# A change to a kernel

A Trainium2 kernel in Tile. Each change is traced through the code before it is run; then its result is given, and at the end why.

## The inputs

From the reference program:

~~~python
kernel_name = 'mk_decoder_preln_d2_seqx_r8_1c85c8'
~~~

The reference program's inputs, by name, type and shape:

~~~text
x: float32 [16, 128, 256]
ctx_2048: float32 [16, 128, 256]
mask_1xSxS2_ff0: float32 [1, 128, 128]
L0_attn_W_Q: float32 [16, 256, 128]
L0_attn_W_K: float32 [16, 256, 128]
L0_attn_W_V: float32 [16, 256, 128]
L0_attn_W_O: float32 [16, 128, 256]
L0_attn_b_Q: float32 [16, 128]
L0_attn_b_K: float32 [16, 128]
L0_attn_b_V: float32 [16, 128]
L0_attn_b_O: float32 [256]
L0_xattn_time_decay: float32 [256]
L0_xattn_time_first: float32 [256]
L0_ffn_router_w: float32 [16, 256]
L0_ffn_w_gate: float32 [16, 256, 176]
L0_ffn_w_up: float32 [16, 256, 176]
L0_ffn_w_down: float32 [16, 176, 256]
L0_ffn_sh_gate: float32 [256, 704]
L0_ffn_sh_up: float32 [256, 704]
L0_ffn_sh_down: float32 [704, 256]
L0_ffn_sh_gate_w: float32 [256, 1]
L1_attn_g_q: float32 [256]
L1_attn_Wq: float32 [256, 256]
L1_attn_bq: float32 [256]
L1_attn_g_kv: float32 [256]
L1_attn_Wkv: float32 [256, 512]
L1_attn_bkv: float32 [512]
L1_attn_g_head: float32 [16]
L1_attn_Wo: float32 [256, 256]
L1_attn_bo: float32 [256]
L1_xattn_Wq: float32 [256, 2048]
L1_xattn_bq: float32 [2048]
L1_xattn_Wk: float32 [256, 512]
L1_xattn_bk: float32 [512]
L1_xattn_Wv: float32 [256, 512]
L1_xattn_bv: float32 [512]
L1_xattn_Wo: float32 [2048, 256]
L1_xattn_qn_w: float32 [128]
L1_xattn_kn_w: float32 [128]
L1_ffn_w_gate: float32 [832, 256]
L1_ffn_w_up: float32 [832, 256]
L1_ffn_w_down: float32 [256, 832]
~~~

## The kernel

This version passes the check below. Parts that the changes do not touch are left out, as marked.

~~~python
import math
from contextlib import ExitStack
import concourse.bass as bass
import concourse.tile as tile
from concourse import mybir
from concourse.masks import make_identity
from concourse._compat import with_exitstack
F32 = mybir.dt.float32
BF16 = mybir.dt.bfloat16
I32 = mybir.dt.int32
AF = mybir.ActivationFunctionType
ALU = mybir.AluOpType
AX = mybir.AxisListType
PSUM = bass.MemoryType.PSUM
P = 128
B = 16
S = 128
D = 256
NK = D // P
G = 4
NG = B // G
GT = G * S
H = 16
DH = 128
HD1 = 16
NKV = 4
E = 16
TOPK = 4
IMOE = 176
HR, HO = IMOE - P, P // 2
WE = 2 * P + HO + HR
CAP = B * S
ROWS = E * CAP
NTILES = B * TOPK + E - 1
ISH = 704
SHJ = (ISH + P - 1) // P
IFF = 832
FFJ = (IFF + P - 1) // P
LN_EPS = 1e-5
ATT_EPS = 1.1920928955078125e-07
RMS_EPS = 1e-6
Q_EPS = 1e-5
IGNORE = -100000.0
NEG = -1e38
MAGIC = 12582912.0
RSQ = 1.0 / math.sqrt(DH)
@with_exitstack
def decoder(ctx, tc, a, out):
    nc = tc.nc
    V, A, PE, GP = nc.vector, nc.scalar, nc.tensor, nc.gpsimd
    const = ctx.enter_context(tc.tile_pool(name="const", bufs=1))
    pools, accstack = {}, ExitStack()
    ctx.enter_context(accstack)
    def openacc():
        pools["acc"] = accstack.enter_context(tc.tile_pool(name="acc", bufs=1, space=PSUM, reuse_waits="tile"))
    openacc()
    def ps4(name, pool="main"):
        return pools[pool].tile([P, 4, P], F32, tag="ps", name=name)
    def ps1(name, pool="main"):
        return pools[pool].tile([P, 512], F32, tag="ps", name=name)
    def vector_load(name, shape, pool=const, eng=nc.scalar):
        t = pool.tile(list(shape), F32, tag=name, name=name)
        eng.dma_start(t, a[name])
        return t
    xg = [const.tile([P, G, D], F32, tag=f"x{g}", name=f"x{g}") for g in range(NG)]
    xt = [xg[b // G][:, b % G, :] for b in range(B)]
    def load_x(g, ts=(0, G)):
        lo, hi = ts
        nc.sync.dma_start(xg[g][:, lo:hi], a["x"][g * G + lo : g * G + hi].rearrange("t s d -> s t d"))
# ... lines 70 to 72 left out
    w0 = w0stack.enter_context(tc.tile_pool(name="w0", bufs=1, reuse_waits="tile"))
    wq = w0.tile([P, NK, H, DH], F32, name="wq")
    wk = w0.tile([P, NK, H, DH], F32, name="wk")
    wv = w0.tile([P, NK, H, DH], F32, name="wv")
    wo = w0.tile([P, H, D], F32, name="wo")
# ... lines 78 to 82 left out
        hs = slice(4 * r, 4 * r + 4)
# ... lines 84 to 89 left out
    ident = const.tile([P, P], F32, name="ident")
    make_identity(nc, ident)
    ident_b = const.tile([P, P], BF16, name="ident_b")
    GP.tensor_copy(ident_b, ident)
    ones = const.tile([P, P], F32, name="ones")
    V.memset(ones, 1.0)
    zeros_b = const.tile([1, 2 * D], BF16, name="zeros_b")
    V.memset(zeros_b, 0.0)
    mhalf = const.tile([P, 2 * H], F32, name="mhalf")
    GP.memset(mhalf, -0.5)
    ET, SPE = mybir.EngineType.PE, mybir.EngineType.SP
    tdecay = vector_load("L0_xattn_time_decay", [P, NK])
    tfirst = vector_load("L0_xattn_time_first", [P, NK])
    def power(v, n):
        power.last = GP.tensor_tensor(v, v, mhalf[:, :n], ALU.pow).ins
    def norm_stats(pool, g, n=G):
        st = pool.tile([P, G, 6], F32, tag="bnst", name="bnst")
        mv = pool.tile([P, G, 2], F32, tag="bnmv", name="bnmv")
        r = pool.tile([P, G], F32, tag="rstd", name="rstd")
        for t in range(G):
            V.bn_stats(st[:, t, :], xt[g * G + t])
            V.bn_aggr(mv[:, t, :], st[:, t, :])
            if (t + 1) % n == 0:
                ts = slice(t + 1 - n, t + 1)
                V.tensor_scalar_add(r[:, ts], mv[:, ts, 1], LN_EPS)
                power(r[:, ts], n)
        return mv, r
    def norm_rows(pool, g, mv, scale):
        hs = []
        for t in range(G):
            h = pool.tile([P, D], F32, tag="hrow", name="hrow", bufs=G)
            V.tensor_scalar(h, xt[g * G + t], mv[:, t, 0:1], scale[:, t : t + 1], ALU.subtract, ALU.mult)
            hs.append(h)
        return hs
    def norm_T(hs, dst, psum):
        pts = [ps4("lnT", psum) for _ in range(NK)]
        for t in range(G):
            for k in range(NK):
                PE.transpose(pts[k][:, t, :], hs[t][:, k * P : (k + 1) * P], ident)
        for k in range(NK):
            nc.any.tensor_copy(dst(k), pts[k])
    def by_tiles(hT, k):
        return hT[:, k, :].rearrange("p (t s) -> p t s", t=G)
    def rows_accumulator(name):
        return pools["acc"].tile([P, G, D], F32, tag="acc", name=name)
    def heads_out(acc, t, zT, w, h0, last):
        for i in range(4):
            ins = PE.matmul(
                acc[:, t, :], zT[:, i, :], w[:, h0 + i, :], start=h0 == 0 and i == 0 and t % 2 == 0,
                stop=last and i == 3, skip_group_check=True,
            )
        return ins.ins
    def last_dim(v, n):
        return v.unsqueeze(len(v.shape)).to_broadcast(list(v.shape) + [n])
    def softmax(pool, sc, p):
        nmax = pool.tile([P, 4], F32, tag="nmax", name="nmax", bufs=3)
        softmax.last = V.tensor_reduce(nmax, sc, AX.X, ALU.max, negate=True).ins
        rs = pool.tile([P, 4], F32, tag="rsum", name="rsum", bufs=4)
        for i in range(4):
            A.activation(p[:, i, :], sc[:, i, :], AF.Exp, bias=nmax[:, i : i + 1], accum_out=rs[:, i : i + 1])
        return rs
    def normalised(p, rs):
        V.reciprocal(rs, rs)
        V.tensor_tensor(p, p, last_dim(rs, S), ALU.mult)
    def heads_T(pool, p):
        pt = ps4("pT")
        for i in range(4):
            PE.transpose(pt[:, i, :], p[:, i, :], ident)
        pT = pool.tile([P, 4, S], F32, tag="probT", name="probT", bufs=2)
        nc.any.tensor_copy(pT, pt)
        return pT
    def pipeline(n, stages):
        for step in range(n + max(lag for _, lag in stages)):
            for f, lag in stages:
                if 0 <= step - lag < n:
                    f(step - lag)
    NQ = H // 4
    def place(u):
        return u // (NQ * G), u // G % NQ, u % G
    SP = S + 1
    rt = ctx.enter_context(tc.tile_pool(name="rt", bufs=1, side="right", reuse_waits="tile"))
    wkvstack = ExitStack()
    wkp = wkvstack.enter_context(tc.tile_pool(name="wkv", bufs=1, side="right", reuse_waits="tile"))
    def flat(v):
        return v.rearrange("p t s -> p (t s)")
    wpad = []
    def wkv_setup():
        wneg = wkp.tile([P, NK], F32, name="wneg")
        A.activation(wneg, tdecay, AF.Exp)
        V.tensor_scalar_mul(wneg, wneg, -1.0)
        for k in range(NK):
            w = wkp.tile([P, G, SP], F32, tag=f"wpad{k}", name=f"wpad{k}")
            GP.tensor_copy(w, last_dim(wneg[:, k : k + 1], SP).to_broadcast([P, G, SP]))
            GP.memset(w[:, :, 0:1], NEG)
            wpad.append(w)
        return wneg
    behind = []
    UNIT, SMALL = 15, 3
    def take(steps, credit, unit=UNIT):
        credit += unit
        while steps and credit > 0:
            cost = next(steps[0], None)
            if cost is None:
                steps.pop(0)
            else:
                credit -= cost
        return min(credit, 0)
    def wkv(g, psum):
# ... lines 198 to 202 left out
        kp = [wkp.tile([P, G, SP], F32, tag=f"kp{k}", name=f"kp{k}") for k in range(NK)]
        yield 3
        hs = norm_rows(wkp, g, mv, rstd)
# ... lines 206 to 209 left out
        for k in range(NK):
            def padded(tag, first):
                r = wkp.tile([P, G, SP], F32, tag=tag, name=tag)
                if first is not None:
                    GP.memset(r[:, :, 0:1], first)
                return r, r[:, :, :S], r[:, :, 1:]
            def plain(tag):
                return wkp.tile([P, G, S], F32, tag=tag, name=tag)
# ... lines 218 to 267 left out
    dram = ctx.enter_context(tc.tile_pool(name="dram", bufs=1, space=bass.MemoryType.DRAM))
    hs = dram.tile([ROWS, D], F32, name="hs")
    idx = rt.tile([P, B, TOPK], I32, name="idx")
    wts = rt.tile([P, B, TOPK], F32, name="wts")
    sg = rt.tile([P, B], F32, name="sg")
    upto = rt.tile([P, B + 1, E], F32, name="upto")
# ... lines 274 to 276 left out
    def some_scatters(n, after=None):
        for f, t, k in scatters[:n]:
            with tc.issue_after(after) if after else ExitStack():
                f(t, k)
        del scatters[:n]
    def route_setup():
        rw = wkp.tile([P, NK, E + 1], F32, name="rw")
        nc.scalar.dma_start(rw, a["L0_ffn_router"].rearrange("(k p) e -> p k e", p=P))
        notfirst = wkp.tile([P, G, E], F32, name="notfirst")
        GP.memset(notfirst, 1.0)
        GP.memset(notfirst[:, :, 0:1], 0.0)
        before = wkp.tile([P, P], BF16, name="before")
# ... lines 289 to 292 left out
        ones_b = wkp.tile([P, P], BF16, name="ones_b")
        GP.memset(ones_b, 1.0)
        kth = wkp.tile([P, TOPK], F32, name="kth")
        for k in range(TOPK):
            GP.memset(kth[:, k : k + 1], float(k + 1))
        first = wkp.tile([P, E], F32, name="first")
        GP.iota(first, pattern=[[CAP, E]], base=0, channel_multiplier=0, allow_small_or_imprecise_dtypes=True)
        GP.memset(upto[:, 0, :], 0.0)
        rc.update(rw=rw, notfirst=notfirst, before=before, ones_b=ones_b, kth=kth, first=first)
        pid = rt.tile([P, 1], F32, name="pid")
        GP.iota(pid, pattern=[[0, 1]], base=0, channel_multiplier=1, allow_small_or_imprecise_dtypes=True)
        jrow = rt.tile([P, P], F32, name="jrow")
        GP.iota(jrow, pattern=[[1, P]], base=0, channel_multiplier=0, allow_small_or_imprecise_dtypes=True)
        vals = rt.tile([P, 2, 2], F32, name="vals")
        start_ = rt.tile([P, 1], F32, name="start")
# ... lines 308 to 312 left out
        onehot = rt.tile([P, 2, E], F32, name="onehot")
        tie = rt.tile([P, 2], F32, name="tie")
# ... lines 315 to 318 left out
        rc.update(jrow=jrow, vals=vals, start=start_, onehot=onehot, tie=tie)
        zero = wkp.tile([P, 2 * D], F32, name="zero")
# ... lines 321 to 326 left out
    def route(g, psum):
# ... lines 328 to 330 left out
        def small(tag, shape, dt=F32):
            return wkp.tile(list(shape), dt, tag=tag, name=tag)
        tiles = slice(g * G, (g + 1) * G)
        mv, rstd = norm_stats(wkp, g)
        hg = rt.tile([P, G, D], F32, tag="hg", name="hg")
# ... lines 336 to 339 left out
        hT = rt.tile([P, NK, GT], F32, tag=f"hT{g}", name=f"hT{g}")
# ... lines 341 to 344 left out
        plg = pools[psum].tile([P, G, 32], F32, tag="ps", name="plg")
# ... lines 346 to 380 left out
        def count(src):
            V.tensor_tensor_scan(
                rank.rearrange("p t e -> p (t e)"), rc["notfirst"].rearrange("p t e -> p (t e)"),
                src.rearrange("p t e -> p (t e)"), 0.0, ALU.mult, ALU.add,
            )
# ... lines 386 to 403 left out
        pc = pools[psum].tile([P, 2, G, E], F32, tag="ps", name="pcnt")
# ... lines 405 to 419 left out
        both = small("both", [P, G, TOPK, E])
        def over_k(v):
            return v.unsqueeze(2).to_broadcast([P, G, TOPK, E])
# ... lines 423 to 432 left out
        def scatter(t, k):
            b = g * G + t
            ins = GP.indirect_dma_start(
                hs[:, :], bass.IndirectOffsetOnAxis(ap=idx[:, b, k : k + 1], axis=0), hg[:, t, :], None,
            ).ins
            tc.declare_no_dep(ins, group="hs", reason="no two tokens of an expert have one place")
            tc.add_to_no_dep_group("hs", ins)
# ... lines 440 to 443 left out
    def wkv_and_route(g, psum):
        yield from wkv(g, psum)
        yield from route(g, psum)
    psum0 = ExitStack()
    for name, n in (("main", 4), ("side", 2)):
        pools[name] = psum0.enter_context(tc.tile_pool(name=f"ps_{name}", bufs=n, space=PSUM, reuse_waits="tile"))
    with tc.tile_pool(name="l0", bufs=2, reuse_waits="tile") as wk0:
        hTs, qTs, kTs, live, accs, norms = {}, {}, {}, {}, {}, {}
        side, last_pool, credit = [], [], [0]
        bo_row = wk0.tile([P, D], F32, name="bo_row", bufs=1)
        def bias_rows():
            pb = ps1("pbo", "side")
            for k in range(NK):
                PE.transpose(pb[:, k * P : (k + 1) * P], bO[:, k : k + 1].to_broadcast([P, P]), ident)
            V.tensor_copy(bo_row, pb[:, :D])
        def norm0(g, part):
            if part == 0:
                norms[g] = norm_stats(wk0, g, G if g else G // 2)
            elif part == 1:
                norms[g] = norm_rows(wk0, g, *norms[g])
            else:
                hTs[g] = wk0.tile([P, NK, GT], F32, tag="hT", name="hT")
                norm_T(norms.pop(g), lambda k: by_tiles(hTs[g], k), "side")
        def add_bias(g):
            GP.tensor_tensor(xg[g], xg[g], bo_row.unsqueeze(1).to_broadcast([P, G, D]), ALU.add)
        def project(g, hq, i):
            h = 4 * hq + i
            for w, bias, dst, tag in ((wq, bQ, qTs, "qT"), (wk, bK, kTs, "kT")):
                pj = ps1("proj")
                for k in range(NK):
                    PE.matmul(pj, w[:, k, h, :], hTs[g][:, k, :], start=k == 0, stop=k == NK - 1)
                r = wk0.tile([P, GT], F32, tag=tag, name=tag, bufs=8)
                A.activation(r, pj, AF.Identity, bias=bias[:, h : h + 1])
                dst[g, hq, i] = r
        def scores(u):
# ... lines 479 to 483 left out
            sc = wk0.tile([P, 4, S], F32, tag="sc", name="sc", bufs=3)
# ... lines 485 to 495 left out
            v = wk0.tile([P, 4, DH], F32, tag="v", name="v", bufs=4)
# ... lines 497 to 499 left out
        def ahead(u):
            g, hq, t = place(u)
            if hq == NQ - 2 and t < 3 and g + 1 < NG:
                with tc.issue_after(softmax.last):
                    norm0(g + 1, t)
            if hq == 0 and t == 2:
                add_bias(g)
            if (u // G + 1) < NG * NQ:
                project(*place(u + G)[:2], t)
        def turn(u):
            p, v = live[u]
            live[u] = heads_T(wk0, p), v
        def values(u):
            g, hq, t = place(u)
            pT, v = live.pop(u)
            pz = ps4("z")
            for i in range(4):
                PE.matmul(pz[:, i, :], v[:, i, :], pT[:, i, :], start=True, stop=True)
            zT = wk0.tile([P, 4, S], F32, tag="zT", name="zT", bufs=2)
            V.tensor_tensor(zT, pz, last_dim(bV[:, 4 * hq : 4 * hq + 4], S), ALU.add)
            live[u] = zT
        def project_out(u):
            g, hq, t = place(u)
            if u + 4 >= NG * NQ * G:
                between(u + 4)
            if hq == 0 and t == 0:
                accs[g] = rows_accumulator("acc_l0")
            behind[:] = [heads_out(accs[g], t, live.pop(u), wo, 4 * hq, hq == NQ - 1)]
            if hq == NQ - 1 and t % 2 == 1:
                x = xg[g][:, t - 1 : t + 1, :]
                V.tensor_tensor(x, x, accs[g][:, t - 1 : t + 1, :], ALU.add)
                if t == G - 1:
                    side.append(wkv_and_route(g, "side" if g + 1 < NG else "main"))
        def between(u):
            some_scatters(2 if u < NG * NQ * G - 4 else 4, last_pool[0])
            with tc.issue_after(softmax.last):
                credit[0] = take(side, credit[0], 20)
        for part in range(3):
# ... lines 538 to 552 left out
    tps = psum1.enter_context(tc.tile_pool(name="tps", bufs=4, space=PSUM, reuse_waits="tile"))
    for name, n, bufs in (("acc", "acc1", 1), ("main", "ps1", 2)):
        pools[name] = psum2.enter_context(
            tc.tile_pool(name=n, bufs=bufs, space=PSUM, side="right", reuse_waits="tile")
        )
    qp = ctx.enter_context(tc.tile_pool(name="ternary", bufs=1, reuse_waits="tile"))
    moestack = ExitStack()
    shstack = ExitStack()
    mp = moestack.enter_context(tc.tile_pool(name="moe", bufs=3, reuse_waits="tile"))
    shp = shstack.enter_context(tc.tile_pool(name="shared", bufs=1, reuse_waits="tile"))
    wsh = shp.tile([P, 2 * NK * ISH + SHJ * D], F32, name="wsh")
    wsg = wsh[:, : NK * ISH].rearrange("p (k i) -> p k i", k=NK)
    wsu = wsh[:, NK * ISH : 2 * NK * ISH].rearrange("p (k i) -> p k i", k=NK)
    wsd = wsh[:, 2 * NK * ISH :].rearrange("p (j d) -> p j d", d=D)
    nc.sync.dma_start(wsg, a["L0_ffn_sh_gate"].rearrange("(k p) i -> p k i", p=P))
    nc.sync.dma_start(wsu, a["L0_ffn_sh_up"].rearrange("(k p) i -> p k i", p=P))
    nfull, HP, HT = ISH // P, P // 2, GT // 2
    assert ISH - nfull * P == HP
    nc.sync.dma_start(wsd[:, :nfull, :], a["L0_ffn_sh_down"][: nfull * P, :].rearrange("(j p) d -> p j d", p=P))
    for c in range(2):
        nc.sync.dma_start(wsd[c * HP : (c + 1) * HP, nfull, :], a["L0_ffn_sh_down"][nfull * P :, :])
    wd = mp.tile([P, E, 2, D], F32, name="wd", bufs=1)
    wdown = a["L0_ffn_w_down"].rearrange("e p d -> p e d")
    nc.sync.dma_start(wd[:, :, 0, :], wdown[:P])
    nc.sync.dma_start(wd[:HR, :, 1, :], wdown[P:])
    acts, saccs, last_pe = {}, {}, []
    def sh_hidden(u):
        g, j = divmod(u, SHJ)
        cols = slice(j * P, min((j + 1) * P, ISH))
        n = GT if j < nfull else HT
        pg, pu = tps.tile([P, GT], F32, tag="t", name="pg"), tps.tile([P, GT], F32, tag="t", name="pu")
        for w, d in ((wsg, pg), (wsu, pu)):
            for k in range(NK):
                for c in range(GT // n):
                    ins = PE.matmul(
                        d[c * HP : c * HP + cols.stop - cols.start, :n], w[:, k, cols],
                        routed_T[g][:, k, c * n : (c + 1) * n], start=k == 0, stop=k == NK - 1,
                    )
        last_pe[:] = [ins.ins]
        s = shp.tile([P, GT], F32, tag="silu", name="silu", bufs=2)
        A.activation(s[:, :n], pg[:, :n], AF.Silu)
        act = shp.tile([P, GT], F32, tag="act", name="act", bufs=3)
        sh_hidden.last = V.tensor_tensor(act[:, :n], s[:, :n], pu[:, :n], ALU.mult).ins
        acts[u] = act
    def sh_down(u):
        g, j = divmod(u, SHJ)
        if j == 0:
            saccs[g] = rows_accumulator("acc_sh")
        acc, act = saccs[g], acts.pop(u)
        for t in range(G) if j < nfull else (0, 2, 1, 3):
            r, at = (slice(0, P), t) if j < nfull else (slice(t // 2 * HP, (t // 2 + 1) * HP), t % 2)
            with tc.issue_after(sh_down.last) if j == 0 and t % 2 else ExitStack():
                sh_down.last = PE.matmul(
                    acc[:, t, :], act[r, at * S : (at + 1) * S], wsd[r, j, :], start=j == 0 and t % 2 == 0,
                    stop=j == SHJ - 1, skip_group_check=True,
                ).ins
        if j == SHJ - 1:
            for t in range(G):
                b = g * G + t
                V.scalar_tensor_tensor(xt[b], acc[:, t, :], sg[:, b : b + 1], xt[b], ALU.mult, ALU.add)
    why = "the map holds each of its candidates once"
    NB = 8
    held, where, live, wes = {}, {}, {}, {}
    def fetch(j):
        row = nc.values_load(
            tmapT[0:1, 1, j : j + 1], engines=[SPE], min_val=0, max_val=ROWS - P, skip_runtime_bounds_check_because=why,
        )
        where[j] = row
        e = nc.values_load(
            tmapT[0:1, 0, j : j + 1], engines=[SPE], min_val=0, max_val=E - 1, skip_runtime_bounds_check_because=why,
        )
        wes[j] = mp.tile([P, NK, WE], F32, tag="we", name="we", bufs=4)
        nc.sync.dma_start(
            wes[j].rearrange("p k i -> p (k i)"), a["L0_ffn_w_in"][bass.ds(e, 1)].rearrange("e p i -> (e p) i"),
        )
        hx = mp.tile([P, D], F32, tag="hx", name="hx", bufs=4)
        ins = nc.sync.dma_start(hx, hs[bass.ds(row, P), :]).ins
        tc.declare_no_dep(ins, group="stores", reason="each tile has rows of its own")
        tc.add_to_no_dep_group("fetches", ins)
        live[j] = hx
    tmapT = rt.tile([1, 2, P], I32, name="tmapT")
    def tile_map():
        per = rt.tile([P, 2, B], F32, name="per")
        for h in range(2):
            sel = mp.tile([P, B, E], F32, tag="ey", name="sel")
# ... lines 638 to 642 left out
        key = rt.tile([P, 2], F32, name="key")
        V.tensor_reduce(key, per, AX.X, ALU.add)
        V.scalar_tensor_tensor(key, key, 2.0 * P, rc["tie"], ALU.mult, ALU.add)
        diag = mp.tile([P, 2, P], F32, tag="hxT", name="diag")
# ... lines 647 to 650 left out
        with tc.issue_after(behind[0]):
            for h in range(2):
                PE.matmul(pkey[:, h * P : (h + 1) * P], ones, diag[:, h, :], start=True, stop=True)
        yield UNIT
        for h in range(2):
            lower = mp.tile([P, 2 * P], F32, tag="hx", name="lower", bufs=4)
# ... lines 657 to 671 left out
    def map_and_first():
        yield from tile_map()
        while scatters:
            yield UNIT
        for j in range(2):
            fetch(j)
    steps = [tail, map_and_first()]
    def advance(u):
        behind[:] = last_pe
        with tc.issue_after(sh_hidden.last):
            advance.credit = take(steps, advance.credit, 10 if u % SHJ == 0 else 17)
        if u == 0:
            advance.power = power.last
        if u >= 2:
            some_scatters(4, advance.power)
    advance.credit = 0
    pipeline(NG * SHJ, [(sh_hidden, 0), (sh_down, 1), (advance, 0)])
    assert not steps and not scatters
    wkvstack.close()
    shstack.close()
    c1 = ctx.enter_context(tc.tile_pool(name="c1", bufs=1, side="right", reuse_waits="tile"))
    xa = ctx.enter_context(tc.tile_pool(name="xa", bufs=1, side="right", reuse_waits="tile"))
    big = ctx.enter_context(tc.tile_pool(name="big", bufs=1, side="right", reuse_waits="tile"))
    wbig = big.tile([P, 2 * NK * NKV * DH + NK * H * DH + H * D], F32, name="wbig")
    raws = [wbig[:, i * FFJ * D : (i + 1) * FFJ * D] for i in range(3)]
    chores = []
    def load(t, src):
        chores.append(lambda: nc.sync.dma_start(t, src))
    def constant(name, shape, src=None):
        t = c1.tile(list(shape), F32, tag=name, name=name)
        load(t, a[name] if src is None else src)
        return t
    def broadcast_load(name, n):
        return constant(name, [P, n], a[name].partition_broadcast(P))
    def by_rows(name):
        return a[name].rearrange("(k p) n -> p k n", p=P)
# ... lines 708 to 721 left out
    def to_shifted(src, scale, lo, hi, eng):
        eng.tensor_scalar(src, src, scale, MAGIC, ALU.mult, ALU.add)
        return eng.tensor_scalar(src, src, MAGIC + hi, MAGIC + lo, ALU.min, ALU.max).ins
    def to_ints(dst, src, scale, lo, hi, eng):
        ins = to_shifted(src, scale, lo, hi, eng)
        A.activation(dst, src, AF.Copy, bias=-MAGIC)
        return ins
    wq3 = {}
    def ternary(name, shape, loads):
        n = shape[1] * shape[2]
        got = {}
        def fetch_():
            w = got["raw"] = raws.pop()
            loads(w[:, :n].rearrange("p (k n) -> p k n", k=shape[1]))
        def sums_(i):
            if i == 0:
                got["part"] = qp.tile([P, 4], F32, tag=f"{name}s", name=f"{name}s")
            with tc.issue_after(softmax.last):
                V.tensor_reduce(
                    got["part"][:, i : i + 1], got["raw"][:, i * n // 4 : (i + 1) * n // 4], AX.X, ALU.add,
                    apply_absolute_value=True,
                )
        def mean_():
            pm = ps1("wsum", "wide")
            PE.matmul(pm[:, 0:4], ones, got["part"], start=True, stop=True)
            mean = qp.tile([P, 1], F32, tag=f"{name}m", name=f"{name}m")
            V.tensor_reduce(mean, pm[:, 0:4], AX.X, ALU.add)
            V.tensor_scalar(mean, mean, 1.0 / (IFF * D), Q_EPS, ALU.mult, ALU.max)
            inv = qp.tile([P, 1], F32, tag=f"{name}i", name=f"{name}i")
            V.reciprocal(inv, mean)
            w = qp.tile(list(shape), BF16, tag=name, name=name)
            got["inv"] = inv
            wq3[name] = w, mean
        def ints_(i):
            if i < 4:
                to_shifted(got["raw"][:, i * n // 4 : (i + 1) * n // 4], got["inv"], -1.0, 1.0, GP)
            if i > 0:
                at = slice((i - 1) * n // 4, i * n // 4)
                with tc.issue_after(inner.last):
                    A.activation(
                        wq3[name][0].rearrange("p k n -> p (k n)")[:, at], got["raw"][:, at], AF.Copy, bias=-MAGIC,
                    )
        def spaced(f, i):
            return [lambda: f(i), *nothing * 2]
        nothing = [lambda: None]
# ... lines 767 to 772 left out
    def down_loads(w):
        nlast = IFF - (FFJ - 1) * P
        GP.memset(w[:, FFJ - 1, :], 0.0)
        src = a["L1_ffn_w_downT"]
        nc.sync.dma_start(w[:, : FFJ - 1, :], src[: (FFJ - 1) * P, :].rearrange("(j p) d -> p j d", p=P))
        nc.sync.dma_start(w[:nlast, FFJ - 1, :], src[(FFJ - 1) * P :, :])
    ternary("wgq", [P, NK, IFF], lambda w: nc.sync.dma_start(w, by_rows("L1_ffn_w_gateT")))
    ternary("wuq", [P, NK, IFF], lambda w: nc.sync.dma_start(w, by_rows("L1_ffn_w_upT")))
    ternary("wdq", [P, FFJ, D], down_loads)
    psum2.close()
    pools["wide"] = ctx.enter_context(tc.tile_pool(name="wide", bufs=4, space=PSUM, side="right", reuse_waits="tile"))
    def turn_in(j):
        hx = live[j]
        pt = tps.tile([P, NK, P], F32, tag="t", name="pht")
        for k in range(NK):
            PE.transpose(pt[:, k, :], hx[:, k * P : (k + 1) * P], ident)
        hT = mp.tile([P, NK, P], F32, tag="hxT", name="hxT")
        A.copy(hT, pt)
        live[j] = hT
    def inner(j):
        if j % NB == 0:
# ... lines 794 to 796 left out
            )
            for i, v in enumerate(vals):
                held[j + i] = v
        hT = live[j]
        pg, we = tps.tile([P, 3, P], F32, tag="t", name="pgu"), wes.pop(j)
        for i, n in ((0, P), (1, P), (2, HO + HR)):
            for k in range(NK):
                PE.matmul(pg[:n, i, :], we[:, k, i * P : i * P + n], hT[:, k, :], start=k == 0, stop=k == NK - 1)
        s = mp.tile([P, 2, P], F32, tag="esilu", name="esilu", bufs=2)
        A.activation(s[:, 0, :], pg[:, 0, :], AF.Silu)
        inner.last = A.activation(s[:HR, 1, :], pg[:HR, 2, :], AF.Silu).ins
        act = mp.tile([P, 2, P], F32, tag="eact", name="eact")
        V.tensor_tensor(act[:, 0, :], s[:, 0, :], pg[:, 1, :], ALU.mult)
        softmax.last = V.tensor_tensor(act[:HR, 1, :], s[:HR, 1, :], pg[HO : HO + HR, 2, :], ALU.mult).ins
        live[j] = act
    def outer(j):
        aT = live.pop(j)
        py = tps.tile([P, D], F32, tag="t", name="pey")
        for k, n in ((0, P), (1, HR)):
            ins = PE.matmul(
                py, aT[:n, k, :], wd[:n, bass.ds(held[j], 1), k, :].rearrange("p e d -> p (e d)"),
                start=k == 0, stop=k == 1,
            )
        last_pe[:] = [ins.ins]
        y = mp.tile([P, D], F32, tag="ey", name="ey")
        nc.any.tensor_copy(y, py)
        ins = nc.sync.dma_start(hs[bass.ds(where[j], P), :], y).ins
        for group in ("stores", "fetches", "gathers"):
            tc.declare_no_dep(ins, group=group, reason="each tile has rows of its own")
        tc.add_to_no_dep_group("stores", ins)
    U = B * NKV
    def flat2(v):
        return v.rearrange("p k n -> p (k n)")
    moments, rows = {}, {}
    def behind_maxima():
        return tc.issue_after(softmax.last) if softmax.last else ExitStack()
    def row_stats(b):
        st = xa.tile([P, 6], F32, tag="bnst", name="bnst", bufs=2)
        mv = xa.tile([P, 2], F32, tag="bnmv", name="bnmv", bufs=6)
        V.bn_stats(st, xt[b])
        V.bn_aggr(mv, st)
        r = xa.tile([P, 1], F32, tag="rstd", name="rstd", bufs=6)
        V.tensor_scalar_add(r, mv[:, 1:2], LN_EPS)
        power(r, 1)
        moments[b] = mv, r
    def row_norm(b):
        mv, r = moments.pop(b)
        h = xa.tile([P, D], F32, tag="hrow", name="hrow", bufs=4)
        with behind_maxima():
            V.tensor_scalar(h, xt[b], mv[:, 0:1], r, ALU.subtract, ALU.mult)
        return h
    def rows_T(h, name, hT=None):
        pt = ps1(name, "wide")
        for k in range(NK):
            PE.transpose(pt[:, k * S : (k + 1) * S], h[:, k * P : (k + 1) * P], ident)
        if hT is None:
            hT = xa.tile([P, NK, S], F32, tag=name, name=name, bufs=2)
        A.copy(flat2(hT), pt[:, :D])
        return hT
    gh = xa.tile([P, 1], F32, name="gh")
# ... lines 857 to 859 left out
    def scaled(w, k, g):
        with tc.issue_after(softmax.last):
            V.tensor_scalar_mul(w[:, k, :], w[:, k, :], g[:, k : k + 1])
    for k in range(NK):
        for w, g in ((wq1, gq1), (wkv1, gkv1)):
            chores.extend([lambda w=w, k=k, g=g: scaled(w, k, g)])
    def prepared():
        V.tensor_tensor(gh, gh, gh, ALU.mult)
        V.tensor_scalar_mul(gh, gh, 1.0 / math.sqrt(HD1))
        for i in range(4):
            V.tensor_tensor(gh, gh, ident[:, 32 * i + HD1 : 32 * i + HD1 + 1], ALU.add)
    spread, vaug = [], []
    for tag in ("hT3", "hg"):
        r = rt.tile([P, 2 * H, 32], F32, tag=tag, name="spread")
# ... lines 874 to 876 left out
    for i in range(2):
        r = xa.tile([P, H, 32], F32, tag=f"vaug{i}", name=f"vaug{i}")
# ... lines 879 to 881 left out
    def by_heads(v):
        return v.rearrange("p (h d) -> p h d", d=HD1)
    def sa_scale(c):
        mv, r = moments[c]
        ms = xa.tile([P, 1], F32, tag="ms", name="ms", bufs=2)
        with behind_maxima():
            V.tensor_scalar(ms, mv[:, 1:2], r, r, ALU.mult, ALU.mult)
        V.tensor_scalar_add(ms, ms, ATT_EPS)
        power(ms, 1)
        rows[c] = ms
    def sa_rows(c):
        with behind_maxima():
            V.tensor_tensor(moments[c][1], moments[c][1], rows[c], ALU.mult)
        rows[c] = row_norm(c)
    def sa_norm_T(c):
        hT1[c] = rows_T(rows.pop(c), "hT1")
    def sa_project(c):
# ... lines 899 to 903 left out
        r = xa.tile([P, 2 * D], F32, tag="qk", name="qk", bufs=2)
# ... lines 905 to 907 left out
        sq = xa.tile([P, 2 * H, HD1], F32, tag="sq1", name="sq1", bufs=1)
        A.activation(sq.rearrange("p h d -> p (h d)"), r, AF.Square)
        ss = xa.tile([P, 2 * H], F32, tag="ss1", name="ss1", bufs=2)
# ... lines 911 to 914 left out
    def turned(c, o, name):
        pt = ps4(name, "wide")
        for j in range(4):
            PE.transpose(pt[:, j, :], spread[c % 2][:, o + 4 * j : o + 4 * j + 4, :].rearrange("p h d -> p (h d)"), ident)
        return pt
    def sa_split(c):
        with tc.issue_after(softmax.late or softmax.last):
            V.tensor_tensor(
                spread[c % 2][:, :, :HD1], by_heads(qk1.pop(c)), last_dim(sums1.pop(c), HD1), ALU.mult,
            )
        pqT = turned(c, 0, "pqT")
        qT = xa.tile([P, 4, S], F32, tag="qT1", name="qT1", bufs=2)
        A.activation(qT, pqT, AF.Copy, scale=gh)
        pkT = turned(c, H, "pkT1")
        kT = xa.tile([P, 4, S], F32, tag="kT1", name="kT1", bufs=2)
        A.copy(kT, pkT)
        heads1[c] = qT, kT
    def sa_scores(c):
        qT, kT = heads1[c]
        ps = [ps4("sc1", "wide") for _ in range(4)]
        for j in range(4):
            for i in range(4):
                r = slice(32 * i, 32 * i + HD1)
                PE.matmul(ps[i][:, j, :], qT[r, j, :], kT[r, j, :], start=True, stop=True)
        nm = xa.tile([P, 4, 4], F32, tag="nm", name="nm", bufs=2)
        for i in range(4):
            V.tensor_reduce(nm[:, i, :], ps[i], AX.X, ALU.max, negate=True)
        V.tensor_copy(spread[c % 2][:, :H, HD1].rearrange("p (c i) -> p i c", i=4), nm)
    def sa_again(c):
        pq2 = turned(c, 0, "pq2T")
        q2T = xa.tile([P, 4, S], F32, tag="q2T", name="q2T")
        A.activation(q2T, pq2, AF.Copy, scale=gh)
        live1[c] = q2T
    def sa_exponents(c):
        q2T, (_, kT) = live1.pop(c), heads1.pop(c)
        ps = [ps4("scT", "wide") for _ in range(4)]
        for j in range(4):
            for i in range(4):
                r = slice(32 * i, 32 * i + 32)
                PE.matmul(ps[i][:, j, :], kT[r, j, :], q2T[r, j, :], start=True, stop=True)
        live1[c] = []
        for i in range(4):
            p = xa.tile([P, 4, S], F32, tag="probT1", name="probT1", bufs=4)
            A.activation(p, ps[i], AF.Exp)
            live1[c].append(p)
    def sa_values(c):
        ps, pz = live1.pop(c), ps4("zsT", "wide")
        for j in range(4):
            for i in range(4):
                PE.matmul(
                    pz[32 * i : 32 * i + 32, j, :], vaug[c % 2][:, 4 * j + i, :], ps[i][:, j, :],
                    start=True, stop=True,
                )
        z = xa.tile([P, 4, S], F32, tag="zsT", name="zsT")
        A.copy(z, pz)
        live1[c] = z
    def sa_back(c):
        zs, pz = live1.pop(c), ps4("zq", "wide")
        for j in range(4):
            PE.transpose(pz[:, j, :], zs[:, j, :], ident)
        heads_ = pz.rearrange("p c (i d) -> p (c i) d", d=32)
        rs = xa.tile([P, H], F32, tag="rs1", name="rs1", bufs=2)
        V.reciprocal(rs, heads_[:, :, HD1])
        z = xa.tile([P, H, HD1], F32, tag="z1", name="z1")
        V.tensor_tensor(z, heads_[:, :, :HD1], last_dim(rs, HD1), ALU.mult)
        live1[c] = z.rearrange("p h d -> p (h d)")
        GP.tensor_tensor(xt[c], xt[c], bo1, ALU.add)
    def sa_out_T(c):
        live1[c] = rows_T(live1[c], "z1T")
    def sa_out(c):
        zT = live1.pop(c)
        py = ps1("py1", "wide")
        for k in range(NK):
            PE.matmul(py[:, :D], zT[:, k, :], wo1[:, k, :], start=k == 0, stop=k == NK - 1)
        V.tensor_tensor(xt[c], xt[c], py[:, :D], ALU.add)
    early = ([(sa_out_T, 3)], [(sa_exponents, 4)], [(sa_values, 4)], [(sa_back, 4), (sa_norm_T, 6)])
    late = ([(sa_project, 5), (sa_again, 4), (sa_out, 3)], [], [], [(sa_scores, 5)])
    last = ([(row_stats, 6)], [(sa_scale, 6)], [(sa_rows, 6), (sa_split, 5)], [])
    apart = {}
    def pieces(table, u):
        b, n = divmod(u, NKV)
        for f, ahead in table[n]:
            if 0 <= b + ahead < B - apart.get(f, 0):
                f(b + ahead)
    backs = {}
    def back_rows(b, ks=range(TOPK)):
        if 0 in ks:
            backs[b] = rt.tile([P, TOPK, D], F32, tag=f"hT{b % 2}", name="back")
        r = backs[b]
        for k in ks:
            ins = GP.indirect_dma_start(
                r[:, k, :], None, hs[:, :], bass.IndirectOffsetOnAxis(ap=idx[:, b, k : k + 1], axis=0),
            ).ins
            tc.add_to_no_dep_group("gathers", ins)
    def back_sums(b):
        r = backs.pop(b)
        with tc.issue_after(softmax.last):
            for k in range(TOPK):
                V.scalar_tensor_tensor(xt[b], r[:, k, :], wts[:, b, k : k + 1], xt[b], ALU.mult, ALU.add)
    LAG, FIRST, APART = 5, 36, 2
    GATHER = TOPK + E - 1 + LAG + 2
    LEAD = 6 * NKV
    def beside(s):
        for _ in range(3):
            if s >= 1 and chores:
                chores.pop(0)()
        if s == FIRST + 6:
            assert not chores
            prepared()
        b, r = divmod(s - GATHER, TOPK)
        if r == 0 and 0 <= b < B - 2:
            back_rows(b)
        b, r = divmod(s - GATHER - 6, TOPK)
        if r == 0 and 0 <= b < B:
            back_sums(b)
        u, r = divmod(s - FIRST, APART)
        if r == 0 and 0 <= u < LEAD:
            u -= LEAD
            for table in (early, late, last):
                pieces(table, u)
            for f, b, at in first_pieces:
                if u == at:
                    f(b)
        i, r = divmod(s - FIRST - 8, 3)
        if r == 0 and 0 <= i < len(last_weights):
            nc.sync.dma_start(*last_weights[i])
    wkvx = wbig[:, : 2 * NK * NKV * DH].rearrange("p (w k n) -> p w k n", w=2, k=NK)
    wqx = wbig[:, 2 * NK * NKV * DH :][:, : NK * H * DH].rearrange("p (n k e) -> p n k e", n=NKV, k=NK)
    wox = wbig[:, 2 * NK * NKV * DH + NK * H * DH :][:, : H * D].rearrange("p (h e) -> p h e", h=H)
    last_weights = [(wkvx[:, j], by_rows(name)) for j, name in enumerate(("L1_xattn_Wk", "L1_xattn_Wv"))]
    for n in range(NKV):
        last_weights.append((wqx[:, n], by_rows("L1_xattn_Wq")[:, :, n * NKV * DH : (n + 1) * NKV * DH]))
# ... lines 1047 to 1049 left out
    hc = rt.tile([P, 2, 2, NK, S], F32, tag="hT2", name="hc")
    hTs, cTs = {}, {}
    def load_context(b):
        cTs[b] = hc[:, 0, b % 2]
        nc.sync.dma_start(cTs[b], a["ctxT"][:, b * S : (b + 1) * S].rearrange("(k p) n -> p k n", p=P))
    def norm_rows_x(b):
        rows[b] = row_norm(b)
    def norm_T_x(b):
        hTs[b] = rows_T(rows.pop(b), "hT", hc[:, 1, b % 2])
    first_pieces = [
        (load_context, 0, -10), (load_context, 1, -9), (row_stats, 0, -8), (norm_rows_x, 0, -7), (norm_T_x, 0, -6),
        (row_stats, 1, -2),
    ]
    softmax.late = None
    with tc.issue_after(sh_down.last):
        with tc.manual_schedule(engines={ET}):
            for s in range(NTILES + LAG):
                for f, lag in ((fetch, 0), (turn_in, 2), (inner, 3), (outer, LAG)):
                    if 0 <= s - lag < NTILES and not (f is fetch and s in where):
                        f(s - lag)
                beside(s)
    moestack.close()
    psum1.close()
    for name, n in (("acc", 1), ("main", 3)):
        pools[name] = ctx.enter_context(tc.tile_pool(name=f"px_{name}", bufs=n, space=PSUM, reuse_waits="tile"))
    xp = ctx.enter_context(tc.tile_pool(name="x1", bufs=1, reuse_waits="tile"))
    qkw = xp.tile([P, 1], F32, name="qkw")
    V.tensor_tensor(qkw, qnw, knw, ALU.mult)
    kraw, kTs, vs, qTs, sqs, sums, rqs, live, accs = ({} for _ in range(9))
    def context_rows(b, w, name):
        pc = ps1(name, "wide")
        for k in range(NK):
            PE.matmul(pc, cTs[b][:, k, :], wkvx[:, w, k, :], start=k == 0, stop=k == NK - 1)
        return pc
    def keys(b):
        pk = context_rows(b, 0, "pk")
        kr = xp.tile([P, NKV, DH], F32, tag="kr", name="kr")
        V.tensor_tensor(flat2(kr), pk, bkx, ALU.add)
        sq = xp.tile([P, NKV, DH], F32, tag="sq", name="ksq", bufs=2)
        A.activation(sq, kr, AF.Square)
        rk = xp.tile([P, NKV], F32, tag="rk", name="rk", bufs=2)
        V.tensor_reduce(rk, sq, AX.X, ALU.add)
        keys.last = V.tensor_scalar(rk, rk, 1.0 / DH, RMS_EPS, ALU.mult, ALU.add).ins
        power(rk, NKV)
        GP.tensor_tensor(kr, kr, last_dim(rk, DH), ALU.mult)
        kraw[b] = kr
    def keys_T(b):
        kr = kraw.pop(b)
        pkT = ps4("pkT", "wide")
        for n in range(NKV):
            PE.transpose(pkT[:, n, :], kr[:, n, :], ident)
        kTs[b] = xp.tile([P, NKV, S], F32, tag="kT", name="kT", bufs=2)
        A.activation(kTs[b], pkT, AF.Copy, scale=qkw)
    def values_in(b):
        pv = context_rows(b, 1, "pv")
        vs[b] = xp.tile([P, NKV, DH], F32, tag="v", name="v", bufs=2)
        A.copy(flat2(vs[b]), pv)
    def project(u):
# ... lines 1108 to 1114 left out
        q = xp.tile([P, 4, S], F32, tag="qT", name="qT", bufs=3)
        with tc.issue_after(keys.last) if u == 0 else ExitStack():
            softmax.late = V.tensor_tensor(q, pj, last_dim(bqx[:, 4 * n : 4 * n + 4], S), ALU.add).ins
        sq = xp.tile([P, 4, S], F32, tag="sq", name="sq", bufs=2)
        A.activation(sq, q, AF.Square)
        qTs[u], sqs[u] = q, sq
    def query_sums(u):
        sq, ps = sqs.pop(u), ps1("ss")
        for i in range(4):
            PE.matmul(ps[32 * i : 32 * i + 32, :S], ones[:, :32], sq[:, i, :], start=True, stop=True)
        r = xp.tile([P, S], F32, tag="ss", name="ss", bufs=2)
        A.copy(r, ps[:, :S])
        sums[u] = ps, r
    def query_norms(u):
        ps, r = sums.pop(u)
        PE.transpose(ps[:, S : 2 * S], r, ident)
        rqs[u] = xp.tile([P, 4], F32, tag="rq", name="rq", bufs=3)
        V.tensor_scalar_add(rqs[u], ps[:, S : 2 * S].rearrange("p (i n) -> p i n", n=32)[:, :, 0], DH * RMS_EPS)
        power(rqs[u], 4)
        query_norms.last = power.last
    def scores(u):
        b, n = divmod(u, NKV)
        q, rq, psc = qTs.pop(u), rqs.pop(u), ps4("sc")
        for i in range(4):
            PE.matmul(psc[:, i, :], q[:, i, :], kTs[b][:, n, :], start=True, stop=True)
        sc = xp.tile([P, 4, S], F32, tag="sc", name="sc", bufs=3)
        for i in range(4):
            V.scalar_tensor_tensor(sc[:, i, :], psc[:, i, :], rq[:, i : i + 1], mask, ALU.mult, ALU.add)
        rs = softmax(xp, sc, sc)
        V.reciprocal(rs, rs)
        GP.tensor_tensor(sc, sc, last_dim(rs, S), ALU.mult)
        live[u] = sc
    def turn(u):
        pt = ps4("pT")
        for i in range(4):
            PE.transpose(pt[:, i, :], live[u][:, i, :], ident)
        pT = xp.tile([P, 4, S], F32, tag="probT", name="probT", bufs=2)
        nc.any.tensor_copy(pT, pt)
        live[u] = pT
    def values(u):
        b, n = divmod(u, NKV)
        pz = ps4("z")
        PE.matmul(
            pz.rearrange("p h q -> p (h q)"), vs[b][:, n, :], live[u].rearrange("p h q -> p (h q)"),
            start=True, stop=True,
        )
        zT = xp.tile([P, 4, S], F32, tag="zT", name="zT", bufs=2)
        A.activation(zT, pz, AF.Identity, bias=bvx[:, n : n + 1])
        live[u] = zT
# ... lines 1164 to 1176 left out
    def act_quant(src, n, tag, peaks=None, parts=None):
        step = xp.tile([P, 1], F32, tag=f"{tag}st", name=f"{tag}st", bufs=2)
# ... lines 1179 to 1183 left out
        sc = xp.tile([P, 1], F32, tag=f"{tag}sc", name=f"{tag}sc", bufs=2)
        V.reciprocal(sc, step)
        q = xp.tile([P, n], BF16, tag=f"{tag}q", name=f"{tag}q")
# ... lines 1187 to 1189 left out
    def transposed(q, n, tag, parts=None):
        nj = (n + P - 1) // P
        pq = pools["wide"].tile([P, nj, P], BF16, tag="ps", name=f"{tag}pT")
        qT = xp.tile([P, nj, P], BF16, tag=f"{tag}T", name=f"{tag}T")
        for lo, hi in parts or ((0, n),):
            for j in range(lo // P, (hi + P - 1) // P):
                m = min(P, n - j * P)
                PE.transpose(pq[:m, j, :], q[:, j * P : j * P + m], ident_b)
            nc.any.tensor_copy(qT[:, lo // P : hi // P, :], pq[:, lo // P : hi // P, :])
            if hi % P:
                nc.any.tensor_copy(qT[: hi % P, hi // P, :], pq[: hi % P, hi // P, :])
        return qT
    half = IFF // 2
    first, second, hidden, peaks = {}, {}, {}, {}
    def parts(b):
        return ((0, FFJ // 2 * P), (FFJ // 2 * P, IFF)) if b == B - 1 else None
    def ff_start(b):
        first[b] = act_quant(row_norm(b), D, "xq")
    def ff_first_T(b):
        xq, dx = first[b]
        hg = xp.tile([P, 1], F32, tag="hgst", name="hgst", bufs=2)
        V.tensor_scalar(hg, dx, wq3["wgq"][1], 0.5, ALU.mult, ALU.mult)
        gu = xp.tile([P, 1], F32, tag="gust", name="gust", bufs=2)
        V.tensor_scalar(gu, dx, wq3["wuq"][1], hg, ALU.mult, ALU.mult)
        first[b] = transposed(xq, D, "xq"), hg, gu
        hidden[b] = xp.tile([P, IFF], F32, tag="hh", name="hh")
    def ff_inner(b, c):
        xqT, hg, gu = first[b]
        cols = slice(c * half, (c + 1) * half)
        pg, pu = ps1("pg", "wide"), ps1("pu", "wide")
# ... lines 1220 to 1222 left out
        s = xp.tile([P, half], F32, tag="s", name="s", bufs=2)
# ... lines 1224 to 1227 left out
        if b >= B - 2:
            if c == 0:
                peaks[b] = xp.tile([P, 2], F32, tag="peaks", name="peaks", bufs=2)
# ... lines 1231 to 1235 left out
    def ff_ints(b):
        second[b] = act_quant(hidden.pop(b), IFF, "hq", peaks.get(b), parts(b))
    def ff_second_T(b):
        hq, dh = second[b]
        second[b] = transposed(hq, IFF, "hq", parts(b)), dh
    def ff_outer(b):
        hqT, dh = second.pop(b)
        py = ps1("py", "wide")
        for j in range(FFJ):
            m = min(P, IFF - j * P)
            PE.matmul(py[:, :D], hqT[:m, j, :], wq3["wdq"][0][:m, j, :], start=j == 0, stop=j == FFJ - 1)
        dd = xp.tile([P, 1], F32, tag="dd", name="dd", bufs=2)
        V.tensor_tensor(dd, dh, wq3["wdq"][1], ALU.mult)
        o = xp.tile([P, D], F32, tag="o", name="o", bufs=2)
        V.scalar_tensor_tensor(o, py[:, :D], dd, xt[b], ALU.mult, ALU.add)
        nc.sync.dma_start(out[b], o)
    def inner0(b):
        ff_inner(b, 0)
    def inner1(b):
        ff_inner(b, 1)
    for n, more in enumerate((
        [(load_context, 2), (norm_rows_x, 1), (keys_T, 1), (ff_first_T, -2), (ff_second_T, -3)],
        [(norm_T_x, 1), (inner0, -2), (ff_outer, -3)],
        [(values_in, 1), (inner1, -2)],
        [(row_stats, 2), (ff_start, -1)],
    )):
# ... lines 1262 to 1271 left out
    def unit(f, u, step=None):
        if 0 <= u < U:
            f(u)
        for f_, n in ends.get((step, f.__name__), ()):
            f_(B - n)
# ... lines 1277 to 1316 left out
    def columns(v, n):
        return np.ascontiguousarray(v.reshape(n, P).T)
# ... lines 1319 to 1336 left out
def kernel(**inputs):
# ... lines 1338 to 1341 left out
    args = {
        k: nc.dram_tensor(f"in_{k}_dram", v.shape, mybir.dt.from_np(v.dtype), kind="ExternalInput").ap()
        for k, v in arrays.items()
    }
    out = nc.dram_tensor("out_0_dram", (B, S, D), F32, kind="ExternalOutput").ap()
# ... lines 1347 to 1351 left out
~~~

## The check

Each version is built for the chip and then run in the instruction-level simulator with its race detector on. The run must end, and the outputs must be finite and agree with the reference within bounds. A version can fail by a data race, a semaphore race, a deadlock, NaN or inf, wrong values, a read of memory that it has not written, or a refusal by the build. The simulator fills memory that was never written with NaN and refuses most reads of bytes that still belong to an earlier tile. Tile gives a tile its slot at its first write; tiles of one tag take their slots in the order in which the code first writes them, while other ready work may be reordered; a deadlock over slots is found when the kernel is built.

## Change 1, to the kernel above

~~~diff
--- before.py
+++ after.py
@@ -571,10 +571,8 @@
     nc.sync.dma_start(wsd[:, :nfull, :], a["L0_ffn_sh_down"][: nfull * P, :].rearrange("(j p) d -> p j d", p=P))
     for c in range(2):
         nc.sync.dma_start(wsd[c * HP : (c + 1) * HP, nfull, :], a["L0_ffn_sh_down"][nfull * P :, :])
-    wd = mp.tile([P, E, 2, D], F32, name="wd", bufs=1)
-    wdown = a["L0_ffn_w_down"].rearrange("e p d -> p e d")
-    nc.sync.dma_start(wd[:, :, 0, :], wdown[:P])
-    nc.sync.dma_start(wd[:HR, :, 1, :], wdown[P:])
+    wd = mp.tile([P, E, D], F32, name="wd", bufs=1)
+    nc.sync.dma_start(wd, a["L0_ffn_w_down"][:, :P].rearrange("e p d -> p e d"))
     acts, saccs, last_pe = {}, {}, []
     def sh_hidden(u):
         g, j = divmod(u, SHJ)
@@ -612,7 +610,7 @@
                 V.scalar_tensor_tensor(xt[b], acc[:, t, :], sg[:, b : b + 1], xt[b], ALU.mult, ALU.add)
     why = "the map holds each of its candidates once"
     NB = 8
-    held, where, live, wes = {}, {}, {}, {}
+    held, where, live, wes, wds = {}, {}, {}, {}, {}
     def fetch(j):
         row = nc.values_load(
             tmapT[0:1, 1, j : j + 1], engines=[SPE], min_val=0, max_val=ROWS - P, skip_runtime_bounds_check_because=why,
@@ -625,6 +623,9 @@
         nc.sync.dma_start(
             wes[j].rearrange("p k i -> p (k i)"), a["L0_ffn_w_in"][bass.ds(e, 1)].rearrange("e p i -> (e p) i"),
         )
+        r = j % 2 * HO
+        wds[j] = mp.tile([P, D], F32, tag="wd2", name="wd2", bufs=7)
+        nc.sync.dma_start(wds[j][r : r + HR], a["L0_ffn_w_down"][bass.ds(e, 1), P:].rearrange("e p d -> (e p) d"))
         hx = mp.tile([P, D], F32, tag="hx", name="hx", bufs=4)
         ins = nc.sync.dma_start(hx, hs[bass.ds(row, P), :]).ins
         tc.declare_no_dep(ins, group="stores", reason="each tile has rows of its own")
@@ -805,25 +806,33 @@
         s = mp.tile([P, 2, P], F32, tag="esilu", name="esilu", bufs=2)
         A.activation(s[:, 0, :], pg[:, 0, :], AF.Silu)
         inner.last = A.activation(s[:HR, 1, :], pg[:HR, 2, :], AF.Silu).ins
-        act = mp.tile([P, 2, P], F32, tag="eact", name="eact")
+        act = mp.tile([P, 2, P], F32, tag="eact", name="eact", bufs=4)
         V.tensor_tensor(act[:, 0, :], s[:, 0, :], pg[:, 1, :], ALU.mult)
-        softmax.last = V.tensor_tensor(act[:HR, 1, :], s[:HR, 1, :], pg[HO : HO + HR, 2, :], ALU.mult).ins
+        r = j % 2 * HO
+        softmax.last = V.tensor_tensor(act[r : r + HR, 1, :], s[:HR, 1, :], pg[HO : HO + HR, 2, :], ALU.mult).ins
         live[j] = act
     def outer(j):
-        aT = live.pop(j)
-        py = tps.tile([P, D], F32, tag="t", name="pey")
+        if j % 2 == 0 and j < NTILES - 1:
+            return
+        js = range(j - j % 2, j + 1)
+        pys = [tps.tile([P, D], F32, tag="t", name="pey") for _ in js]
         for k, n in ((0, P), (1, HR)):
-            ins = PE.matmul(
-                py, aT[:n, k, :], wd[:n, bass.ds(held[j], 1), k, :].rearrange("p e d -> p (e d)"),
-                start=k == 0, stop=k == 1,
-            )
+            for py, j in zip(pys, js):
+                r = j % 2 * HO if k else 0
+                ins = PE.matmul(
+                    py, live[j][r : r + n, k, :],
+                    wds.pop(j)[r : r + n] if k else wd[:, bass.ds(held[j], 1), :].rearrange("p e d -> p (e d)"),
+                    start=k == 0, stop=k == 1,
+                )
         last_pe[:] = [ins.ins]
-        y = mp.tile([P, D], F32, tag="ey", name="ey")
-        nc.any.tensor_copy(y, py)
-        ins = nc.sync.dma_start(hs[bass.ds(where[j], P), :], y).ins
-        for group in ("stores", "fetches", "gathers"):
-            tc.declare_no_dep(ins, group=group, reason="each tile has rows of its own")
-        tc.add_to_no_dep_group("stores", ins)
+        for py, j in zip(pys, js):
+            live.pop(j)
+            y = mp.tile([P, D], F32, tag="ey", name="ey")
+            nc.any.tensor_copy(y, py)
+            ins = nc.sync.dma_start(hs[bass.ds(where[j], P), :], y).ins
+            for group in ("stores", "fetches", "gathers"):
+                tc.declare_no_dep(ins, group=group, reason="each tile has rows of its own")
+            tc.add_to_no_dep_group("stores", ins)
     U = B * NKV
     def flat2(v):
         return v.rearrange("p k n -> p (k n)")
@@ -1011,7 +1020,7 @@
         with tc.issue_after(softmax.last):
             for k in range(TOPK):
                 V.scalar_tensor_tensor(xt[b], r[:, k, :], wts[:, b, k : k + 1], xt[b], ALU.mult, ALU.add)
-    LAG, FIRST, APART = 5, 36, 2
+    LAG, FIRST, APART = 6, 36, 2
     GATHER = TOPK + E - 1 + LAG + 2
     LEAD = 6 * NKV
     def beside(s):
@@ -1064,7 +1073,7 @@
     with tc.issue_after(sh_down.last):
         with tc.manual_schedule(engines={ET}):
             for s in range(NTILES + LAG):
-                for f, lag in ((fetch, 0), (turn_in, 2), (inner, 3), (outer, LAG)):
+                for f, lag in ((fetch, 0), (turn_in, 2), (inner, 3), (outer, LAG - 1)):
                     if 0 <= s - lag < NTILES and not (f is fetch and s in where):
                         f(s - lag)
                 beside(s)
~~~

### Trace

1. The hunks in order.
- H1: `wd` shrinks from [128,16,2,256] to [128,16,256] (32 KiB to 16 KiB per partition), one DMA of rows 0..127 of each expert.
- H2: new dict `wds`.
- H3: `fetch` loads rows 128..175 of expert `e` into tag `wd2` ([128,256] fp32, 7 slots), partitions r..r+47, r = j%2·64.
- H4: tag `eact` goes from the pool's 3 slots to 4. The second product is written to `act[r:r+48,1,:]`. `outer` handles tiles in pairs, with two `pey` tiles of PSUM tag `t` (4 slots), two `ey` tiles and two stores to `hs`.
- H5: LAG goes from 5 to 6, which moves GATHER and the loop length.
- H6: `outer` runs at lag LAG−1 = 5.

2. Constants. HR = 176−128 = 48, HO = 64. NTILES = 16·4+16−1 = 79, so j runs 0..78. GATHER was 4+15+5+2 = 26 and is now 27. The loop runs s = 0..84.

3. Does every tile reach `outer`? outer(j) is called at s = j+5.
- j=0 (s=5): even and below 78, returns.
- j=1 (s=6): js = range(0,2).
- j=41 (s=46): js = {40,41}.
- j=77 (s=82): js = {76,77}.
- j=78 (s=83): `j < NTILES - 1` is false, js = range(78,79).

All 79 are stored. The inner `for py, j in zip(pys, js)` rebinds `j` only after `js` is formed. The conditional expression pops `wds` only for k=1, once per tile.

4. Are the `wd2` bytes written before the read? fetch(j) writes `wds[j][r : r + HR]` and the k=1 matmul reads `wds.pop(j)[r : r + n]` with n=48 and the same r: 0..47 for even j, 64..111 for odd j. No unwritten partition is read. fetch(0) and fetch(1) run early in `map_and_first`, and the new load sits in the same function, so they fill `wds[0]` and `wds[1]`. The register `e` is loaded on SPE and the DMA goes on `nc.sync`, which matches. The source rearrange `(e p) d` has e of size 1, giving [48,256] with 1 KiB contiguous rows.

5. Does `act` agree? inner(j) writes `act[r : r + HR, 1, :]`, and outer reads `live[j][r : r + n, 1, :]`. The matmul's two SBUF operands both start at partition 64 for odd j. The Trainium skill, TensorE page, asks that the tile's row match the operands' start partition, one of 0/32/64/96, and 64 qualifies. For k=0, r=0 and n=128, and `act[:, 0, :]` is fully written.

The VectorE product for odd j reads `s` from SBUF partition 0 and `pg` from PSUM partition 64, and writes partition 64. It has one PSUM input and one SBUF input, so the rule on two SBUF inputs starting apart is not engaged. The 48 partitions from 64 end at 111, inside the upper half, the same span the `pg[HO : HO + HR]` operand has.

6. PSUM banks and written-bits for a pair. PE order is py0 k0 (start), py1 k0 (start), py0 k1, py1 k1. Each `pey` is its own tile, padded to a bank, and two live tiles do not share one. So py1's start clears only its own bank's bits, and py0's k1 still accumulates. The two k=1 matmuls, row tiles 0 and 64, write different banks, as the Trainium skill's PSUM page requires of different row tiles.

Within py1's bank, a full 128-row matmul is followed by a row-64 matmul. The page speaks of different row tiles of one tiling mode, and these two occupy overlapping rows 64..111 in different modes. py0's k1 also stands between them. A printed precedent exists in `sh_down`, where the j=5 row-64 matmul adds onto banks written by full-row ones, but the closing fact is that the two are in different modes, beside the row overlap.

7. Slots of tag `t` (4). After `psum2.close()` the loop's users are `pht`, `pgu` and `pey`. An even step s writes pht(s−2), pgu(s−3), pey, pey. An odd step writes pht and pgu. Each tile is released by ScalarE or VectorE readers traced in the same step: `A.copy(hT, pt)`, the Silus and products, and `tensor_copy(y, py)`. In an even step the first `pey` may need a slot held by a tile of the previous step, and the second may wait on the other one. Those readers depend only on work traced before them: PE's, the Silus, and what frees the slots they write, for `ey` the earlier stores. Both `pey` are live together with at most pht and pgu of the same step, four in all, so no cycle forms.

8. Slots of `eact` (4). act(j) is written at s=j+3. An even j is read at s=j+6 and an odd j at s=j+5. At s=6, inner(3) precedes outer(1), so acts 0,1,2,3 are live: exactly 4. At s=7, act 4 takes a slot freed by the s=6 matmuls. At s=8, acts 2,3,4,5 are live. The count reaches 4 and never passes it. The last tile, act 78, is read at s=83.

9. Slots of `wd2` (7). At s=6, fetch(6) precedes outer(1), so 0..6 are live: 7. At s=7, 2..7 are live. At s=8, 2..8 are live: 7 again. fetch(j+7) waits on k=1 matmuls traced in an earlier step, so the SP queue is not blocked on anything behind it. `we` and `hx` are unchanged. `ey` has 3 slots and takes two per even step, each released by its store. SBUF changes by −16 KiB +7 KiB +1 KiB, a net drop of 8 KiB.

10. The register `held[j]`. It is loaded in inner at j%8==0 for eight tiles; the lines that load it are left out. Pair (6,7) is used at s=12, after the load for 8..15 at s=11. Before the change held[7] was also used at s=12, so the batch's life ends at the same step. `where[j]` for even j lives one step longer, one more SP register.

11. Gathers against stores on `hs`. back_rows(b) runs at s = 27+4b for b = 0..13. At s=27, an odd step, outer(22) returns, so stores traced cover j ≤ 21. Before the change, at s=26, outer(21) had run, also j ≤ 21. At b=5, s=47 covers j ≤ 41, against s=46 and j ≤ 41 before. At b=13, s=79 covers j ≤ 73, against s=78 and j ≤ 73. The sets are equal because 21+4b is odd and closes a pair. From the constant, the need is about j ≤ 4b+18 or a little above, inside 21+4b. The ordering in `tile_map` is partly left out, as are the gathers for b = 14, 15.

The gathers declare no exemption, so they still depend on earlier stores. Stores are exempt from "stores", "fetches" and "gathers", and each writes its own `where[j]` rows. The store of tile j still follows its fetch through hx, hT, act, py and y.

12. back_sums(b) runs at s = 33+4b. For b=12 that is s=81 ≤ 84, and b=13 needs 85. Before the change it was 32+4b with last s=83: b=12 at 80, b=13 at 84, not reached. The same set 0..12 runs in the loop. The layer-1 pieces stay at s = 36+2(u+24): row_stats(0) at u=−24 is s=36, after back_sums(0) at 33. row_stats(c) falls at s = 36+8c, and back_sums(c) at 33+4c precedes it. `first_pieces` touch b ≤ 1 only, long summed. `hc` on tag hT2 and `backs` on hT0/hT1 keep their order.

13. Weighing. No step led to a failure. The tightest places are `eact` and `wd2`, both at exactly their slot counts, and the row-64 accumulation into py1. The riskiest new access is the gather of `hs` behind delayed stores, closed by `GATHER = TOPK + E - 1 + LAG + 2` growing with LAG. The forecast is a pass.

Verdict before the run: it passes the check (chance of passing: 80 in 100).

### Result

The version passed the check.

## Why change 1 passed

A near version failed with a data race:

~~~text
PsumBankConflict: PSUM bank conflict (core 0): PE WRITE(pey_5460) and the earlier PE WRITE(pey_5460) both use PSUM bank 0, partitions 0-31, and nothing orders them: the earlier instruction is PE instruction #1837 and engine PE is only synchronized with PE instructions through #1820. PSUM collision: two Tensor Engine matmuls from different row tiles (stationary operands at SBUF partitions 0 and 64, tiling mode 64x128) write the same PSUM bank quadrant (partitions 0-127 and 0-127) without ordering. The PE array runs different row tiles of one tiling mode concurrently; on trn2 this is NRT error 1004 (PSUM_COLLISION) at 4 or more fp32 columns per matmul and silently wrong sums at 1-2 columns.
[cut]
~~~

From that version to this one:

~~~diff
--- before.py
+++ after.py
@@ -816,20 +816,19 @@
             return
         js = range(j - j % 2, j + 1)
-        py = tps.tile([P, 2, D], F32, tag="t", name="pey")
+        pys = [tps.tile([P, D], F32, tag="t", name="pey") for _ in js]
         for k, n in ((0, P), (1, HR)):
-            for i, j in enumerate(js):
+            for py, j in zip(pys, js):
                 r = j % 2 * HO if k else 0
                 ins = PE.matmul(
-                    py[:, i, :], live[j][r : r + n, k, :],
+                    py, live[j][r : r + n, k, :],
                     wds.pop(j)[r : r + n] if k else wd[:, bass.ds(held[j], 1), :].rearrange("p e d -> p (e d)"),
-                    start=k == i == 0, stop=k == 1, skip_group_check=True,
+                    start=k == 0, stop=k == 1,
                 )
         last_pe[:] = [ins.ins]
-        y = mp.tile([P, 2, D], F32, tag="ey", name="ey")
-        n = len(js)
-        nc.any.tensor_copy(y[:, :n, :], py[:, :n, :])
-        for i, j in enumerate(js):
+        for py, j in zip(pys, js):
             live.pop(j)
-            ins = nc.sync.dma_start(hs[bass.ds(where[j], P), :], y[:, i, :]).ins
+            y = mp.tile([P, D], F32, tag="ey", name="ey")
+            nc.any.tensor_copy(y, py)
+            ins = nc.sync.dma_start(hs[bass.ds(where[j], P), :], y).ins
             for group in ("stores", "fetches", "gathers"):
                 tc.declare_no_dep(ins, group=group, reason="each tile has rows of its own")
~~~

The weakest place is the k=1 pass of `outer`. For a pair of tiles, `r = j % 2 * HO if k else 0` starts the two 48-row matmuls at SBUF partitions 0 and 64. They are issued back to back and each writes 128 PSUM partitions.

The deciding rule comes from the Trainium skill's PSUM page, and the message repeats it: matmuls from different row tiles of one tiling mode must not write one bank quadrant at the same time, and queue order does not keep them apart.

The line that keeps it right is `pys = [tps.tile([P, D], F32, tag="t", name="pey") for _ in js]`. Two live PSUM tiles get separate banks, so each row tile has its own. Each group can also use `start=k == 0` without clearing the other's written-bits.

The near version had `py = tps.tile([P, 2, D], ...)`, which is 2·256·4 = 2048 bytes, one bank. The message reports two PE writes to `pey_5460` in bank 0 with stationary operands at partitions 0 and 64, which fits those two k=1 matmuls. At 256 columns per matmul, above the message's threshold of 4, this is error 1004 on trn2.

The slot counts also hold exactly: `eact` peaks at 4 of 4 and `wd2` at 7 of 7. The chip was not run.

The trace in hindsight. Step 6 decided it: each `pey` has its own bank, so the row-0 and row-64 matmuls write different banks.

Step 7, "An odd step writes pht and pgu", is false at s=83, which writes only one `pey` (j=78), at s=81, which writes only pgu(78), and at s=1, which writes no tile of tag `t`. Its list for an even step is false at the ends too: s=0 and s=84 write none, s=2 writes only pht(0), s=4 writes no `pey`, and s=82 writes only the two `pey`. Step 8, "An even j is read at s=j+6", is false for j=78, read at s=83. For the same reason step 10's longer life of `where[j]` for even j does not hold for j=78, and step 9's two `ey` per even step holds only from s=6 to s=82, with one more at s=83.

Step 11's bound "about j ≤ 4b+18" was a guess on left-out `tile_map` lines; step 10 rested on left-out lines of `inner`. The pass shows that neither led to a failure in the simulator on the inputs of the check; it does not establish the bound itself. The build shows that the slot counts suffice. Step 6's "row overlap" argument for py1 was an inference, not run on a chip.

To carry over. When a change places matmul operands at different SBUF start partitions (0 and 64 here) so that they run as separate row tiles of one tiling mode, compute the bytes of each PSUM output tile and check that no two of those matmuls write the same bank quadrant without ordering.
